# A change to a kernel

A Trainium2 kernel in raw Bass. Each change is traced through the code before it is run; then its result is given, and at the end why.

## The inputs

The reference program's inputs, by name, type and shape:

~~~text
L0_attn_X: float32 [2, 1024, 128]
L0_attn_Wq: float32 [8, 8]
L0_attn_Wk: float32 [8, 8]
L0_attn_Wv: float32 [8, 8]
L0_attn_Wo: float32 [128, 128]
L0_attn_bo: float32 [128]
L0_ffn_w_gate: float32 [128, 8]
L0_ffn_b_gate: float32 [8]
L0_ffn_W1: float32 [8, 128, 512]
L0_ffn_b1: float32 [8, 512]
L0_ffn_W2: float32 [8, 512, 128]
L0_ffn_b2: float32 [8, 128]
L1_attn_W_attn: float32 [128, 384]
L1_attn_b_attn: float32 [384]
L1_attn_W_proj: float32 [128, 128]
L1_attn_b_proj: float32 [128]
L1_attn_bias_table: float32 [32, 16]
L1_ffn_W_gate: float32 [128, 8]
L1_ffn_b_gate: float32 [8]
L1_ffn_W1: float32 [8, 128, 128]
L1_ffn_b1: float32 [8, 128]
L1_ffn_W2: float32 [8, 128, 128]
L1_ffn_b2: float32 [8, 128]
L2_attn_Wq: float32 [128, 128]
L2_attn_bq: float32 [128]
L2_attn_Wk: float32 [128, 128]
L2_attn_bk: float32 [128]
L2_attn_Wv: float32 [128, 128]
L2_attn_bv: float32 [128]
L2_attn_Wo: float32 [128, 128]
L2_attn_bo: float32 [128]
L2_ffn_w_gate: float32 [352, 128]
L2_ffn_w_up: float32 [352, 128]
L2_ffn_w_down: float32 [128, 352]
L3_attn_ln_w: float32 [128]
L3_attn_ln_b: float32 [128]
L3_attn_Wh: float32 [128, 512]
L3_attn_bh: float32 [512]
L3_attn_Wqk: float32 [128, 128]
L3_attn_bqk: float32 [128]
L3_attn_qk_w: float32 [4, 128]
L3_attn_qk_b: float32 [4, 128]
L3_attn_rel_table: float32 [32]
L3_attn_Wout: float32 [256, 128]
L3_attn_bout: float32 [128]
L3_ffn_attn_mask: bool [512, 512]
L3_ffn_Wg: float32 [128, 16]
L3_ffn_Wq: float32 [16, 128, 64]
L3_ffn_bq: float32 [16, 64]
L3_ffn_Wkv: float32 [16, 128, 128]
L3_ffn_bkv: float32 [16, 128]
L3_ffn_Wo: float32 [16, 64, 128]
L3_ffn_bo: float32 [128]
L3_ffn_ln_g: float32 [128]
L3_ffn_ln_b: float32 [128]
~~~

## The kernel

This version passes the check below. Parts that the changes do not touch are left out, as marked.

~~~python
from contextlib import ExitStack
import numpy as np
import concourse.bass as bass
from concourse import mybir
F32 = mybir.dt.float32
BF16 = mybir.dt.bfloat16
I32 = mybir.dt.int32
ALU = mybir.AluOpType
ACT = mybir.ActivationFunctionType
AX = mybir.AxisListType
P = 128
BATCH = 2
SEQ = 1024
TOK = BATCH * SEQ
NT = TOK // P
BT = SEQ // P
HEADS = 16
HD = P // HEADS
PARTS = 3
CHUNKS = 4
CT = NT // CHUNKS
PAIRS = ((0, 0), (0, 1), (0, 2), (1, 0), (1, 1), (2, 0))
NP_ = len(PAIRS)
ROWS = HD * NP_
SROWS = ROWS + 2
VW = 32
QUAD = 4
NQUAD = BATCH * HEADS // QUAD
LN_EPS = 1e-5
NEG = -1e30
BUCKETS = 32
NEAR = 2 * P
HALF = P // 2
REACH = 112
NEARBY = HALF + REACH
EXPERTS = 8
MLP = 4
# ... lines 38 to 44 stand in the diff
    def __init__(self, nc, ctx, eng, name):
        self.eng, self.sem, self.n, self.base = eng, nc.alloc_semaphore(name), 0, None
    def done(self, ins):
        self.n += 1
        ins.then_inc(self.sem, 1)
    def settle(self):
        if self.base is None:
            self.eng.wait_ge(self.sem, self.n)
        else:
            self.eng.wait_ge(self.sem, self.base + self.n)
    def step(self, ins):
        self.done(ins)
        self.settle()
    def enter(self, index, per_turn):
        self.start, self.turn, self.base = self.n, per_turn, index * per_turn
    def leave(self, turns):
        assert self.n - self.start == self.turn, (self.n - self.start, self.turn)
        self.n, self.base = self.start + self.turn * turns, None
def rows_bcast(ap, parts):
    return ap.rearrange("(a n) -> a n", a=1).to_broadcast([parts, ap.shape[0]])
def column(ap):
    return ap.rearrange("(n a) -> n a", a=1)
def front_phase(nc, S, name, layer, xn, loads=None):
    with nc.cleanup_on_exit(), ExitStack() as ctx:
        sb = lambda n, s, d=F32: ctx.enter_context(nc.sbuf_tensor(f"{name}_{n}", s, d))
        sem = lambda n: nc.alloc_semaphore(f"{name}_{n}")
        W = CT * P
        E = EXPERTS
        first = loads is not None
        stats = sb("stats", [P, NT, 6])
        mv = sb("mv", [P, NT, 2])
        std = sb("std", [P, NT])
        rstd = sb("rstd", [P, NT])
        eps = sb("eps", [P, 1])
        full = sb("full", [P, 2, W])
        rest = sb("rest", [P, 2, W])
        parts = sb("parts", [P, 2, 2, PARTS, W], BF16)
        v = S.vo[:, 1:, :].rearrange("p q s -> p (q s)").rearrange("p (b h t c) -> p b h t c", b=BATCH, h=HEADS, t=BT)
# ... lines 83 to 94 left out
        if first:
            ones_row = sb("ones_row", [2, SEQ], BF16)
# ... lines 97 to 107 left out
        def _(pe):
# ... lines 109 to 111 left out
            for c in range(CHUNKS + 1):
# ... lines 113 to 123 left out
                for side in range(2):
# ... lines 125 to 127 left out
                    nc.tensor.matmul(ps[:, j % 3, :], S.wqk[layer][side], S.xnT[:, k * W:(k + 1) * W],
# ... lines 129 to 131 left out
                for i in range(CT):
                    t = CT * k + i
                    last = nc.tensor.matmul(pv[:, k % 2, i * P:(i + 1) * P], S.xnT[:, t * P:(t + 1) * P],
                                            S.wv[layer], start=True, stop=True)
                last.then_inc(v_proj, 1)
                if first:
                    for i in range(CT):
                        t = CT * k + i
                        last = nc.tensor.matmul(gp[:, t * E:(t + 1) * E], S.xnT[:, t * P:(t + 1) * P],
# ... lines 141 to 152 left out
        def _(act):
# ... lines 154 to 163 left out
            def middle(j):
                act.wait_ge(rest_ready, j + 1)
                nc.scalar.copy(parts[:, j // 2 % 2, j % 2, 1, :], rest[:, j % 2, :]).then_inc(mid_ready, 1)
# ... lines 167 to 169 left out
            for c in range(CHUNKS + 1):
                if c < CHUNKS:
                    act.wait_ge(turned, c + 1)
                    nc.scalar.copy(S.xnT[:, c * W:(c + 1) * W], tp[:, c % 2, :]).then_inc(copied, 1)
# ... lines 174 to 195 left out
            if first:
# ... lines 197 to 199 left out
                nc.scalar.copy(total[:], tp[:, 0, 0:P]).then_inc(total_kept, 1)
        @block.vector
        def _(dve):
# ... lines 203 to 230 left out
            def values(k):
# ... lines 232 to 236 left out
                src = pv[:, k % 2, :].rearrange("p (t h d) -> p h t d", h=HEADS, d=HD)
                if layer == 0:
                    nc.vector.tensor_copy(to, src).then_inc(v_done, 1)
                else:
                    nc.vector.tensor_tensor(to, src, S.bv[:].rearrange("p (h d) -> p h d", h=HEADS).unsqueeze(2)
                                            .to_broadcast([P, HEADS, CT, HD]), ALU.add).then_inc(v_done, 1)
# ... lines 243 to 308 left out
        def _(sp):
            if first:
# ... lines 311 to 314 left out
                for jj in range(2):
                    sp.dma_start(S.b_still[64 * jj + ROWS:64 * jj + SROWS].rearrange("r b p t -> r (b p) t"),
                                 ones_row[:].unsqueeze(1).to_broadcast([2, 4, SEQ])).then_inc(ones_loaded, 16)
            for k in range(CHUNKS):
                to = S.stack[k // 2, :, :, :, k % 2 * W:(k % 2 + 1) * W]
                for side in range(2):
                    sp.wait_ge(split, 2 * k + side + 1)
                    for at, n in ((0, 3), (3, 2), (5, 1)):
                        part = 0 if side else (0, 3, 5).index(at)
                        src = parts[:, k % 2, side, part:part + (n if side else 1), :]
                        sp.dma_start(to[:, at:at + n, side, :], src.to_broadcast([P, n, W])
# ... lines 326 to 330 left out
def unit_columns(unit, causal):
    return (512 * unit[2], min(512 * (unit[2] + 1), (unit[1] + 1) * P)) if causal else (0, SEQ)
# ... lines 333 to 336 left out
    before = np.cumsum([0] + cost * 3) / total
# ... lines 338 to 344 left out
def project_tile(nc, S, layer, t, out):
    BQ = HEADS // QUAD
# ... lines 347 to 354 left out
def load_inverses(eng, S, inverses):
    return eng.dma_start(inverses[:], bass.AP(S.inverse_dram.tensor, 0, [[SEQ, QUAD], [0, VW], [1, SEQ]]))
def divide_heads(nc, S, q, inverses):
    return nc.gpsimd.tensor_tensor(S.vo[:, q, :], S.vo[:, q, :], inverses[:], ALU.mult)
def attention_phase(nc, S, name, causal, loads=(), weights=None, sort=False):
# ... lines 360 to 364 left out
    LATE, TURN = uses.index("late"), uses.index("turn")
    PAIR_END = [uses.index((pr, BT - 1, 1 if causal else 0, 1)) + 1 for pr in range(2)]
    NM, WIDE = (4, 512) if causal else (2, SEQ)
# ... lines 368 to 374 left out
    tiles_from = NQUAD * USES + (2 if sort else 1)
    tile_every = (starts[0] - (tiles_from - NQUAD * USES)) // BT
    A_DMA, B_DMA = (96, 176) if causal else (64, 112)
    AROWS, BROWS = (ROWS + BT, SROWS + BT) if causal else (ROWS, SROWS)
    COLS = HALF if causal else P
    assert G % 2 == 0 and starts[0] < USES + LATE
    with nc.cleanup_on_exit(), ExitStack() as ctx:
        sb = lambda n, s, d=F32: ctx.enter_context(nc.sbuf_tensor(f"{name}_{n}", s, d))
        sem = lambda n: nc.alloc_semaphore(f"{name}_{n}")
        slot_v = sb("slot_v", [P, 2, QUAD, BT, VW])
        if causal:
            bias_a = sb("bias_a", [P, 2, NEARBY], BF16)
            bias_b = sb("bias_b", [P, 2, 2, PARTS, NEARBY], BF16)
        probs = sb("probs", [P, 2, QUAD, 512])
        negmax = sb("negmax", [P, 2, 2 * BT])
        negmax2 = sb("negmax2", [P, 2 * BT])
        if weights is not None:
            blocks = weights.shape[1] // FP4 // 2
            fp4_tmp = {n: sb(n, [P, blocks * FP4]) for n in ("u", "magic")}
            fp4_tmp.update({n: sb(n, [P, blocks]) for n in ("inv", "big")})
        sums, inverse = (sb(n, [P, VW]) for n in ("sums", "inverse"))
        inverses = sb("inverses", [P, SEQ])
        sums_loaded, inverted, inverse_stored, inverses_loaded, divided, biased = (
            sem(n) for n in ("sums_loaded", "inverted", "inverse_stored", "inverses_loaded", "divided", "biased"))
        mparts = sb("mparts", [2 * BT, 2, 2, P], BF16)
        mbank = ctx.enter_context(nc.psum_tensor(f"{name}_mbank", [P, NM, WIDE], F32))
        ebank = ctx.enter_context(nc.psum_tensor(f"{name}_ebank", [P, NE, 512], F32))
        acc = ctx.enter_context(nc.psum_tensor(f"{name}_acc", [P, 512], F32))
        a_loaded = [sem(f"a_loaded{pr}") for pr in range(2)]
        b_loaded = [sem(f"b_loaded{buf}") for buf in range(2)]
        rows_loaded = [sem(f"rows_loaded{pr}") for pr in range(2)]
        zeroed, late_loaded, m_full, m_empty, combined, part_ready, e_full, p_full, p_empty, acc_empty = (
            sem(n) for n in ("zeroed", "late_loaded", "m_full", "m_empty", "combined", "part_ready",
                             "e_full", "p_full", "p_empty", "acc_empty"))
        if sort:
            W = P + NEAR
            spare = S.xn[:].rearrange("p t c -> p (t c)")
            table = spare[0:BUCKETS + 1, 0:2 * W]
# ... lines 413 to 421 stand in the diff
            rows_cleared, expert_loaded, rows_sorted, sorted_loaded = (
                sem(n) for n in ("rows_cleared", "expert_loaded", "rows_sorted", "sorted_loaded"))
        block = ctx.enter_context(nc.Block())
        a_src = S.stack_heads.rearrange("(q pr jj) r (s t) -> pr jj s q r t", pr=2, jj=2, s=2)
        b_src = S.stack_heads.rearrange("(q pr jj) r (s t) -> jj s q r pr t", pr=2, jj=2, s=2)
        @block.sync
        def _(sp):
            def load_a(q, pr, only=(0, 1)):
                for jj in only:
                    for s, dst in enumerate((S.a_still[64 * jj:64 * jj + ROWS, pr, :],
                                             S.a_moving[64 * jj:64 * jj + ROWS, pr, :])):
                        sp.dma_start(dst, a_src[pr, jj, s][bass.ds(q, 1)].rearrange("o r t -> (o r) t")
                                     ).then_inc(a_loaded[pr], 16)
                    if causal:
                        sp.dma_start(bias_a[64 * jj:64 * (jj + 1), pr, :], S.hankel(q * QUAD + (2 * pr + jj), PARTS)
                                     ).then_inc(a_loaded[pr], 16)
            def load_b(q, buf):
                for jj in range(2):
                    src = [b_src[jj, s][bass.ds(q, 1)].rearrange("o r pr t -> (o r) pr t") for s in range(2)]
                    for h in range(2):
                        sp.dma_start(S.b_moving[64 * jj:64 * jj + ROWS, buf, h], src[0][:, :, 512 * h:512 * (h + 1)]
                                     ).then_inc(b_loaded[buf], 16)
                    sp.dma_start(S.b_still[64 * jj:64 * jj + ROWS, buf], src[1]).then_inc(b_loaded[buf], 16)
                sp.dma_start(slot_v[:, buf].rearrange("p j t c -> p (j t c)"),
                             S.vo[:, bass.ds(q + 1, 1), :].rearrange("p o c -> p (o c)")).then_inc(b_loaded[buf], 16)
                if causal:
                    for j in range(QUAD):
                        sp.dma_start(bias_b[64 * (j % 2):64 * (j % 2 + 1), buf, j // 2],
                                     S.hankel(q * QUAD + j, None)).then_inc(b_loaded[buf], 16)
            def load_rows(q, h):
                for jj in range(2):
                    for i in range(2):
                        row = 64 * jj + ROWS + i
                        sp.dma_start(S.b_moving[row:row + 1, q % 2, h],
                                     mparts[8 * jj:8 * (jj + 1), h, i, :]).then_inc(rows_loaded[h], 16)
            def load_masks():
                keys = lambda n: mask16[:, 0:1, :].to_broadcast([BT, n, SEQ])
                queries = lambda h: mask16[:, 1:2, 512 * h:512 * (h + 1)].to_broadcast([BT, 2, 512])
                sp.wait_ge(masks_ready, 1)
                for jj in range(2):
                    a, b = (slice(64 * jj + n, 64 * jj + n + BT) for n in (ROWS, SROWS))
                    sp.dma_start(S.a_moving[a], keys(2)).then_inc(masks_stored, 16)
                    sp.dma_start(S.a_still[a], mask16[:, 1:2, :].to_broadcast([BT, 2, SEQ])).then_inc(masks_stored, 16)
                    sp.dma_start(S.b_still[b].rearrange("r b p t -> r (b p) t"), keys(4)).then_inc(masks_stored, 16)
                    for buf in range(2):
                        for h in range(2):
                            sp.dma_start(S.b_moving[b, buf, h], queries(h)).then_inc(masks_stored, 16)
            ahead = starts[0] >= PAIR_END[0]
            load_a(0, 0, (0,))
            load_a(0, 1)
            load_b(0, 0)
            load_b(1, 1)
            if sort:
                sp.dma_start(table, S.buckets).then_inc(table_loaded, 16)
                sp.dma_start(rel[0:BUCKETS, :], S.bias_table).then_inc(table_loaded, 16)
            for q in range(NQUAD):
                if q:
                    sp.wait_ge(m_empty, NM + q * USES + (LATE + 1))
                    load_rows(q - 1, 1)
                if q > 1 and ahead:
                    sp.wait_ge(p_empty, (q - 1) * G + 2)
                    load_b(q, q % 2)
                sp.wait_ge(m_empty, NM + q * USES + (TURN + 1))
                load_rows(q, 0)
                if q + 1 == NQUAD:
                    break
                if q and not ahead:
                    sp.wait_ge(p_empty, q * G + 2)
                    load_b(q + 1, (q + 1) % 2)
                for pr in range(2):
                    sp.wait_ge(m_full, q * USES + PAIR_END[pr])
                    load_a(q + 1, pr)
            sp.wait_ge(m_empty, NM + NQUAD * USES + 1)
            load_rows(NQUAD - 1, 1)
            if sort:
# ... lines 497 to 503 stand in the diff
        def _(pool):
            if loads:
                pool.wait_ge(m_full, USES)
            for dst, src in loads:
                pool.dma_start(dst, src).then_inc(late_loaded, 16)
# ... lines 509 to 515 stand in the diff
                    nc.gpsimd.indirect_dma_start(
                        out=S.sorted_dram, out_offset=bass.IndirectOffsetOnAxis(ap=S.slot[:, t:t + 1], axis=0),
                        in_=S.xr[:, t, :], in_offset=None).then_inc(rows_sorted, 16)
                pool.wait_ge(rows_sorted, 16 * NT)
                pool.dma_start(S.sorted[:], S.sorted_dram.rearrange("(b p) c -> p b c", p=P)).then_inc(sorted_loaded, 16)
            if loads:
                pool.wait_ge(late_loaded, 16 * len(loads))
            nc.gpsimd.tensor_tensor(S.x[:], S.x[:], S.b_row[:, layer, :].unsqueeze(1).to_broadcast([P, NT, P]), ALU.add
                                    ).then_inc(biased, 1)
# ... lines 525 to 532 stand in the diff
                load_inverses(pool, S, inverses).then_inc(inverses_loaded, 16)
                pool.wait_ge(inverses_loaded, 16 * (q + 1))
                divide_heads(nc, S, q, inverses).then_inc(divided, 1)
                pool.wait_ge(divided, q + 1)
            if sort:
                pool.wait_ge(sorted_loaded, 16)
                pool.wait_ge(expert_loaded, 16 * AHEAD)
        @block.tensor
        def _(pe):
            def transpose_maxima(n, units_done, quads_done, h):
                pe.wait_ge(m_empty, max(NM + units_done, n + 1))
                if quads_done and causal:
                    pe.wait_ge(combined, quads_done)
                bank = n % NM
                nc.tensor.transpose(mbank[0:2 * BT, bank, 0:P], negmax[:, h, :], S.ident[:]).then_inc(m_full, 1)
            def a_use(q, use):
                bank = (q * USES + use) % NM
                if uses[use] in ("late", "turn"):
                    late = uses[use] == "late"
                    transpose_maxima(q * USES + use, q * USES + (use - 2), q if late else 0, 1 if late else 0)
                    yield
                    return
                pr, qt, k, jj = uses[use]
                if (qt, jj) == (0, 0):
                    pe.wait_ge(a_loaded[pr], q * A_DMA + A_DMA)
                pe.wait_ge(m_empty, q * USES + (use + 1))
                left, right = unit_columns(uses[use], causal)
                rows, mine = slice(64 * jj, 64 * jj + AROWS), slice(64 * jj, 64 * (jj + 1))
                turn = S.anti[mine, 64 * (1 - jj):64 * (2 - jj)]
                for lo in range(left, right, 512):
                    hi = min(lo + 512, right)
                    at = [qt * P + COLS * c for c in range(P // COLS)]
                    near = [(max(n - REACH, lo), min(n + HALF, hi)) if causal else (0, 0) for n in at]
                    for c, (first, end) in enumerate(near):
                        last = nc.tensor.matmul(mbank[COLS * c:COLS * (c + 1), bank, lo - left:hi - left],
                                                S.a_still[rows, pr, at[c]:at[c] + COLS], S.a_moving[rows, pr, lo:hi],
# ... lines 569 to 577 left out
            def scores(q, g, j, buf):
# ... lines 579 to 595 left out
                for part in range(PARTS if near else 0):
                    for c in range(2):
                        at = kt * P + HALF * c - 512 * h
                        first, end = max(at, 0), min(at + NEARBY, 512)
                        if first < end:
                            last = nc.tensor.matmul(ebank[HALF * c:HALF * (c + 1), s % NE, first:end], turn,
                                                    bias_b[mine, buf, pr, part, first - at:end - at],
                                                    start=False, stop=part == PARTS - 1)
# ... lines 604 to 646 left out
            def first_pass(n, end):
                for n in range(n, end):
                    if n < NQUAD * USES:
                        yield from a_use(n // USES, n % USES)
                    elif n == NQUAD * USES:
                        transpose_maxima(n, n, NQUAD, 1)
                    elif n == NQUAD * USES + 1 and sort:
# ... lines 654 to 657 left out
            def projected(t):
                n = tiles_from + t
                pe.wait_ge(m_empty, NQUAD * USES + max(t + 2, NM + 1))
                if sort and t == 0:
                    pe.wait_ge(bias_parts, 6)
                pe.wait_ge(divided, BATCH * 2)
                project_tile(nc, S, layer, t, mbank[:, n % NM, 0:P]).then_inc(m_full, 1)
            def bias_rows():
                pe.wait_ge(table_loaded, 32)
                pe.wait_ge(rel_filled, 1)
                pe.wait_ge(m_empty, NQUAD * USES + 2)
                for side in range(2):
                    last = nc.tensor.matmul(mbank[0:HEADS, 1, 512 * side:512 * side + W], rel,
                                            table[:, side * W:(side + 1) * W], start=True, stop=True)
# ... lines 672 to 675 left out
            for q in range(NQUAD):
                turn(q)
            values(NQUAD - 1, G - 1, (NQUAD - 1) % 2)
        @block.scalar
        def _(act):
            for s, dst in enumerate((S.a_still[64:64 + ROWS, 0, :], S.a_moving[64:64 + ROWS, 0, :])):
                act.dma_start(dst, a_src[0, 1, s, 0]).then_inc(a_loaded[0], 16)
            if causal:
                act.dma_start(bias_a[64:P, 0, :], S.hankel(1, PARTS)).then_inc(a_loaded[0], 16)
            nc.scalar.preload_act_table(ACT.Exp)
            act.sem_inc(p_full, NE)
            act.sem_inc(acc_empty, 1)
            def copy_out(n):
                q, h = divmod(n, 2)
                end = max(g for g in range(G) if groups[g][0] == h)
                act.wait_ge(p_empty, q * G + (end + 3))
                nc.scalar.copy(S.vo[:, q, 512 * h:512 * (h + 1)], acc[:]).then_inc(acc_empty, 1)
            for q in range(NQUAD):
                for g, (h, kt) in enumerate(groups):
                    act.wait_ge(p_empty, q * G + (g + 1))
                    for j in range(QUAD):
                        s = g * QUAD + j
                        act.wait_ge(e_full, q * STEPS + (s + 1))
                        if kt == 0 and j == 3 and q + h:
                            copy_out(2 * q + h - 1)
                        nc.scalar.activation(probs[:, g % 2, j, lows[g]:512], ebank[:, s % NE, lows[g]:512],
                                             ACT.Exp).then_inc(p_full, 1)
            copy_out(2 * NQUAD - 1)
        @block.vector
        def _(dve):
            dve.sem_inc(m_empty, NM)
            nc.vector.memset(negmax[:], 0.0).then_inc(zeroed, 1)
            if sort:
                nc.vector.memset(rel[BUCKETS:BUCKETS + 1, :], 1.0).then_inc(rel_filled, 1)
            dve.wait_ge(zeroed, 1)
            def split(index, number, loads, bank, h):
                dve.wait_ge(m_full, index)
                if loads is not None:
                    dve.wait_ge(rows_loaded[h], loads)
                src = mbank[0:2 * BT, bank, 0:P]
                nc.vector.tensor_copy(mparts[:, h, 0, :], src).then_inc(part_ready, 1)
                dve.wait_ge(part_ready, number)
                nc.vector.tensor_tensor(mparts[:, h, 1, :], src, mparts[:, h, 0, :],
                                        ALU.subtract).then_inc(m_empty, 1)
            def invert(q):
                dve.wait_ge(sums_loaded, 16 * (q + 1))
# ... lines 722 to 729 stand in the diff
                    elif what == "turn":
                        split(index, q * 2 + 2, q * 64 if loaded else None, (index - 1) % NM, 0)
                    else:
                        pr, qt, k, jj = what
                        dve.wait_ge(m_full, index)
                        at = jj * BT + pr * HTILES + qt % HTILES
                        to = negmax2 if k else negmax[:, qt // HTILES, :]
                        left, right = unit_columns(what, causal)
                        nc.vector.tensor_reduce(to[:, at:at + 1], mbank[:, (index - 1) % NM, 0:right - left],
                                                AX.X, ALU.max, negate=True).then_inc(m_empty, 1)
                if causal:
                    dve.wait_ge(m_empty, NM + (q + 1) * USES)
                    nc.vector.tensor_tensor(negmax[:, 1, :], negmax[:, 1, :], negmax2[:], ALU.min
                                            ).then_inc(combined, 1)
            for q in range(NQUAD):
                quad(q, q >= 1, q >= 2)
            split(NQUAD * USES + 1, NQUAD * 2 + 1, NQUAD * 64 - 64, NQUAD * USES % NM, 1)
            if sort:
                dve.wait_ge(m_full, NQUAD * USES + 2)
                nc.vector.tensor_copy(brow, mbank[0:HEADS, 1, 0:W]).then_inc(bias_parts, 1)
                dve.wait_ge(bias_parts, 1)
                nc.vector.tensor_copy(bparts[:, 0, :], brow).then_inc(bias_parts, 1)
                dve.wait_ge(bias_parts, 2)
                nc.vector.tensor_tensor(brow2, brow, bparts[:, 0, :], ALU.subtract).then_inc(bias_parts, 1)
                dve.wait_ge(bias_parts, 3)
                nc.vector.tensor_copy(bparts[:, 1, :], brow2).then_inc(bias_parts, 1)
                dve.wait_ge(bias_parts, 4)
                nc.vector.tensor_tensor(bparts[:, 2, :], brow2, bparts[:, 1, :], ALU.subtract
                                        ).then_inc(bias_parts, 1)
                nc.vector.tensor_copy(bparts[:, 3, :], mbank[0:HEADS, 1, 512:512 + W]).then_inc(bias_parts, 1)
                dve.wait_ge(late_loaded, 16 * len(loads))
                nc.vector.tensor_copy(S.anti[:], S.anti32[:]).then_inc(scaled, 1)
                nc.vector.tensor_scalar(S.bqk[:, 0:1], S.bqk_raw[:, 0:1], 1.0 / np.sqrt(HD), None, ALU.mult
                                        ).then_inc(scaled, 1)
                nc.vector.tensor_copy(S.bqk[:, 1:2], S.bqk_raw[:, 1:2]).then_inc(scaled, 1)
                for at, by in ((0, 1.0), (2, 1.0 / GROUP), (4, 1.0), (6, 1.0 / GROUP)):
                    nc.vector.tensor_scalar(S.aff3[:, at:at + 2], S.aff3_raw[:, at:at + 2], by, None, ALU.mult
                                            ).then_inc(scaled, 1)
                for e in range(EXPERTS):
                    nc.vector.memset(S.falling[:, e:e + 1], float(EXPERTS - e)).then_inc(scaled, 1)
                dve.wait_ge(scaled, 7 + EXPERTS)
            if weights is not None:
                own = Order(nc, ctx, dve, f"{name}_dve")
# ... lines 773 to 782 stand in the diff
            dve.wait_ge(m_empty, NM + NQUAD * USES + 1 + BT)
def fetch_expert(nc, S, b):
    return nc.gpsimd.indirect_dma_start(
        out=S.expert[:, b % AHEAD, :], out_offset=None, in_=S.expert_rows,
        in_offset=bass.IndirectOffsetOnAxis(ap=S.expert_at[:, b:b + 1], axis=0))
def experts_and_projection(nc, S, name):
    BETWEEN = [9, 12, 15, 18]
    with nc.cleanup_on_exit(), ExitStack() as ctx:
        sb = lambda n, s, d=F32: ctx.enter_context(nc.sbuf_tensor(f"{name}_{n}", s, d))
        sem = lambda n: nc.alloc_semaphore(f"{name}_{n}")
        xT = sb("xT", [P, 2, P])
        hid = sb("hid", [P, 2, MLP, P])
        raw = sb("raw", [P, 2, P])
        y = sb("y", [P, 3, P])
        token = sb("token", [P, NB], I32)
        sums, inverse = (sb(n, [P, VW]) for n in ("sums", "inverse"))
        inverses = sb("inverses", [P, SEQ])
        back = S.vo[:, 0:TOK // SEQ, :].rearrange("p q s -> p (q s)").rearrange("p (t c) -> p t c", c=P)
        bank = lambda n, k: ctx.enter_context(nc.psum_tensor(f"{name}_{n}", [P, k, 512], F32))
        tp, hp, yp = bank("tp", 1), bank("hp", 2), bank("yp", 1)
        pr = bank("pr", 2)
        (turned, x_ready, h_full, h_done, y_full, raw_ready, y_ready, tokens_ready, summed,
         sums_loaded, inverted, inverse_stored, inverses_loaded, divided, product, added) = (
            sem(n) for n in ("turned", "x_ready", "h_full", "h_done", "y_full", "raw_ready", "y_ready",
                             "tokens_ready", "summed", "sums_loaded", "inverted", "inverse_stored",
                             "inverses_loaded", "divided", "product", "added"))
        expert_loaded = [sem(f"expert_loaded{i}") for i in range(AHEAD)]
        sent = [sem(f"sent{i}") for i in range(3)]
        returned = [sem(f"returned{i}") for i in range(4)]
        block = ctx.enter_context(nc.Block())
        weights = lambda b: S.expert[:, b % AHEAD, :]
        hidden_w = lambda b, m: weights(b)[:, m * P:(m + 1) * P]
        out_w = lambda b, m: weights(b)[:, (MLP + m) * P:(MLP + m + 1) * P]
        bias1 = lambda b, m: weights(b)[:, 2 * MLP * P + m:2 * MLP * P + m + 1]
        bias2 = lambda b: weights(b)[:, 2 * MLP * P + MLP:ERW]
        @block.tensor
        def _(pe):
# ... lines 820 to 823 left out
            def hidden(b):
                pe.wait_ge(x_ready, b + 1)
                if b >= AHEAD:
                    pe.wait_ge(expert_loaded[b % AHEAD], 16 * (b // AHEAD))
# ... lines 828 to 841 left out
            def project(i):
                if i >= 2:
                    pe.wait_ge(added, i - 1)
                if i == 0:
                    pe.wait_ge(divided, 1)
# ... lines 847 to 861 left out
        def _(act):
            def relu(b):
# ... lines 864 to 866 left out
                if b >= AHEAD:
                    act.wait_ge(expert_loaded[b % AHEAD], 16 * (b // AHEAD))
# ... lines 869 to 878 left out
        def _(dve):
            nc.vector.tensor_copy(token[:], S.sorted[:, :, P + 1]).then_inc(tokens_ready, 1)
            def take(b):
                dve.wait_ge(turned, b + 1)
                if b >= 2:
                    dve.wait_ge(h_full, b - 1)
                nc.vector.tensor_copy(xT[:, b % 2, :], tp[:, 0, 0:P]).then_inc(x_ready, 1)
            def project(i):
                dve.wait_ge(product, i + 1)
                nc.vector.tensor_tensor(S.x[:, BT + i, :], pr[:, i % 2, 0:P], S.x[:, BT + i, :], ALU.add
                                        ).then_inc(added, 1)
            def result(b):
                dve.wait_ge(y_full, b + 1)
                if b >= 2:
                    dve.wait_ge(y_ready, b - 1)
                nc.vector.tensor_tensor(raw[:, b % 2, :], yp[:, 0, 0:P], bias2(b), ALU.add).then_inc(raw_ready, 1)
                dve.wait_ge(raw_ready, b + 1)
                if b >= 3:
                    dve.wait_ge(sent[b % 3], 16 * (b // 3))
                nc.vector.tensor_scalar(y[:, b % 3, :], raw[:, b % 2, :], S.sorted[:, b, P:P + 1], None,
                                        ALU.mult).then_inc(y_ready, 1)
            take(0)
            take(1)
            dve.wait_ge(sums_loaded, 16)
            nc.vector.reciprocal(inverse[:], sums[:]).then_inc(inverted, 1)
            for b in range(NB):
                if b + 2 < NB:
                    take(b + 2)
                if b in BETWEEN:
                    project(BETWEEN.index(b))
                result(b)
            for i in range(CT, BT):
                project(i)
            dve.wait_ge(added, BT)
            for i in range(4):
                dve.wait_ge(returned[i], 16)
                part = slice(i * NT // 4, (i + 1) * NT // 4)
                nc.vector.tensor_tensor(S.x[:, part, :], S.x[:, part, :], back[:, part, :], ALU.add).then_inc(summed, 1)
# ... lines 917 to 924 stand in the diff
                nc.gpsimd.indirect_dma_start(
                    out=S.spread_dram, out_offset=bass.IndirectOffsetOnAxis(ap=token[:, b:b + 1], axis=0),
# ... lines 927 to 932 stand in the diff
            sp.wait_ge(inverted, 1)
            store_inverses(sp, S, inverse).then_inc(inverse_stored, 16)
            sp.wait_ge(inverse_stored, 16)
            load_inverses(sp, S, inverses).then_inc(inverses_loaded, 16)
            for i in range(3):
                sp.wait_ge(sent[i], 16 * ((NB - 1 - i) // 3 + 1))
            for i in range(4):
                part = slice(i * NT // 4, (i + 1) * NT // 4)
                sp.dma_start(back[:, part, :],
                             S.spread_dram[0:TOK].rearrange("(t p) c -> p t c", p=P)[:, part, :]
                             ).then_inc(returned[i], 16)
            for i in range(4):
                sp.wait_ge(returned[i], 16)
def moe_phase(nc, S, name, w_gate, gate_bias, w1, b1, w2, b2):
    CH = 512
    CT = CH // P
    NC = TOK // CH
    HB = 3
    PROJECT = [10, 13]
    E = EXPERTS
    pairs = [(c, e) for c in range(NC) for e in range(E)]
    with nc.cleanup_on_exit(), ExitStack() as ctx:
        sb = lambda n, s, d=F32: ctx.enter_context(nc.sbuf_tensor(f"{name}_{n}", s, d))
        sem = lambda n: nc.alloc_semaphore(f"{name}_{n}")
        logit, tie, pick, left, pick2, w = (
            sb(n, [P, NT, E]) for n in ("logit", "tie", "pick", "left", "pick2", "w"))
        mx = sb("mx", [P, 4, NT])
        wT = sb("wT", [P, P])
        wE = sb("wE", [E, TOK])
        hid = sb("hid", [P, 2, CH])
        sums, inverse = (sb(n, [P, VW]) for n in ("sums", "inverse"))
        inverses = sb("inverses", [P, SEQ])
        gp = ctx.enter_context(nc.psum_tensor(f"{name}_gp", [P, 512], F32))
        bp = ctx.enter_context(nc.psum_tensor(f"{name}_bp", [P, 512], F32))
        hp = ctx.enter_context(nc.psum_tensor(f"{name}_hp", [P, HB, 512], F32))
        yp = ctx.enter_context(nc.psum_tensor(f"{name}_yp", [P, 2, 512], F32))
        pr = ctx.enter_context(nc.psum_tensor(f"{name}_pr", [P, 512], F32))
        sums_loaded, inverted, inverse_stored, inverses_loaded, divided, product, projected = (
            sem(n) for n in ("sums_loaded", "inverted", "inverse_stored", "inverses_loaded", "divided", "product",
# ... lines 972 to 978 left out
        def _(pe):
            for t in range(NT):
                last = nc.tensor.matmul(gp[:, t * E:(t + 1) * E], S.xnT[:, t * P:(t + 1) * P], w_gate,
                                        start=True, stop=True)
            last.then_inc(gated, 1)
            def hidden(i):
# ... lines 985 to 987 left out
                nc.tensor.matmul(hp[:, i % HB, :], w1[:, e, :], S.xnT[:, c * CH:(c + 1) * CH],
# ... lines 989 to 1007 left out
            def project(k):
                if k:
                    pe.wait_ge(projected, k)
                else:
                    pe.wait_ge(divided, 1)
# ... lines 1013 to 1037 left out
        def _(pool):
            pool.wait_ge(inverses_loaded, 16)
            divide_heads(nc, S, NQUAD - 1, inverses).then_inc(divided, 1)
            pool.wait_ge(divided, 1)
        @block.sync
        def _(sp):
            gather_sums(sp, S, NQUAD - 1, sums).then_inc(sums_loaded, 16)
# ... lines 1045 to 1047 left out
            load_inverses(sp, S, inverses).then_inc(inverses_loaded, 16)
# ... lines 1049 to 1126 left out
def second_phase(nc, S, name):
# ... lines 1128 to 1131 left out
    W = CT * P
    HALF = NT * P // 2
    with nc.cleanup_on_exit(), ExitStack() as ctx:
        sb = lambda n, s, d=F32: ctx.enter_context(nc.sbuf_tensor(f"{name}_{n}", s, d))
        sem = lambda n: nc.alloc_semaphore(f"{name}_{n}")
# ... lines 1137 to 1141 left out
        expo = sb("expo", [P, 2, 2, W])
        relu = sb("relu", [P, 2, 2, W])
        z = sb("z", [P, 2, W])
# ... lines 1145 to 1147 left out
        state = sb("state", [P, BATCH, P + HEADS])
        total = sb("total", [P, BATCH])
        raw = sb("raw", [P, P])
        den = sb("den", [P, 2, G, HEADS])
        rden = sb("rden", [P, 2, G, HEADS])
# ... lines 1153 to 1164 left out
        tmp = {"u": sb("u", [P, HALF]), "magic": sb("magic", [P, HALF])}
        tmp.update({n: sb(n, [P, HALF // FP4]) for n in ("inv", "big")})
# ... lines 1167 to 1183 left out
        chunk = lambda c: slice(c * W, (c + 1) * W)
# ... lines 1185 to 1187 left out
        def _(pe):
# ... lines 1189 to 1215 left out
            def project(c):
# ... lines 1217 to 1219 left out
                nc.tensor.matmul(lq[:, 0, :], S.wot[:, 0, :], S.xnT[:, chunk(c)], start=True, stop=True
# ... lines 1221 to 1223 left out
                for i in range(CT):
                    last = nc.tensor.matmul(lq[:, 1, tile(i)], S.xnT[:, tile(CT * c + i)], S.wot[:, 1, :],
# ... lines 1226 to 1229 left out
                for i in range(CT):
                    last = nc.tensor.matmul(yv[:, 0, tile(i)], S.xnT[:, tile(CT * c + i)], S.wot[:, 2, :],
# ... lines 1232 to 1243 left out
            def attend(g):
# ... lines 1245 to 1248 left out
                for t in range(G * g, G * g + G):
                    at = t % G * (P + HEADS)
                    last = nc.tensor.matmul(lq[:, g % 2, at:at + P + HEADS], qT[:, tile(t)], state[:, t // BT, :],
# ... lines 1252 to 1332 left out
        def _(act):
# ... lines 1334 to 1340 left out
            def take_x(c):
                nc.scalar.copy(S.xnT[:, chunk(c)], tp[:, take("x", c), :]).then_inc(tp_empty, 1)
# ... lines 1343 to 1355 left out
            def value(c):
                act.wait_ge(v_full, c + 1)
                nc.scalar.copy(v[:, CT * c:CT * (c + 1), 0:P], yv[:, 0, :].rearrange("p (t c) -> p t c", c=P)
                               ).then_inc(v_ready, 1)
            def take_xq(c):
                nc.scalar.copy(xqT[:, chunk(c)], tp[:, take("xq", c), :]).then_inc(tp_empty, 1)
            def take_y(g):
# ... lines 1363 to 1365 left out
                nc.scalar.copy(yT[:, g % 2].rearrange("p t c -> p (t c)"), yv[:, 0, 0:G * P]).then_inc(y_copied, 1)
# ... lines 1367 to 1371 left out
            def take_h(t):
# ... lines 1373 to 1376 left out
                nc.scalar.copy(hT[0:FC[2][1], t % 2, :, :].rearrange("p j c -> p (j c)"), b[0:FC[2][1], 0, 0:3 * P])
                nc.scalar.copy(hT[FC[2][1]:P, t % 2, 0:2, :].rearrange("p j c -> p (j c)"), b[FC[2][1]:P, 0, 0:2 * P]
                               ).then_inc(h_copied, 1)
            for i in range(2):
                nc.scalar.copy(wgu[:, i, :], tp[:, take("w", i), 0:3 * P]).then_inc(tp_empty, 1)
            b = take("w", 2)
            nc.scalar.copy(wd[0:FC[2][1], :, :].rearrange("p j c -> p (j c)"), tp[0:FC[2][1], b, 0:3 * P])
            nc.scalar.copy(wd[FC[2][1]:P, 0:2, :].rearrange("p j c -> p (j c)"), tp[FC[2][1]:P, b, 0:2 * P]
# ... lines 1385 to 1409 left out
        def _(pool):
# ... lines 1411 to 1415 left out
            for i in range(2):
                pool.wait_ge(xu_ready, i + 1)
                nc.gpsimd.tensor_tensor(fp4_wide(xq[:, i * HALF:(i + 1) * HALF]), fp4_wide(tmp["u"][:]),
# ... lines 1419 to 1426 left out
        def _(dve):
# ... lines 1428 to 1459 left out
            def keys(b):
                dve.wait_ge(kv_full, b + 1)
                own.step(V.tensor_copy(total[:, b:b + 1], kp[:, 0, P:P + 1]))
                own.done(V.tensor_tensor(state[:, b, P:P + HEADS], S.head_of[:],
                                         total[:, b:b + 1].to_broadcast([P, HEADS]), ALU.mult))
# ... lines 1465 to 1469 left out
            src = lambda i: S.xn[:].rearrange("p t c -> p (t c)")[:, i * HALF:(i + 1) * HALF]
# ... lines 1471 to 1488 left out
            def average(g):
                dve.wait_ge(o_full, g + 1)
                o = lq[:, g % 2, 0:G * (P + HEADS)].rearrange("p (t c) -> p t c", t=G)
                V.tensor_scalar(den[:, g % 2], o[:, :, P:P + HEADS], 1e-6, None, ALU.max).then_inc(den_ready, 1)
# ... lines 1493 to 1497 left out
                V.tensor_tensor(y[:, g % 2].rearrange("p t (h d) -> p t h d", d=HD),
                                o[:, :, 0:P].rearrange("p t (h d) -> p t h d", d=HD),
                                rden[:, g % 2].unsqueeze(3).to_broadcast([P, G, HEADS, HD]), ALU.mult
# ... lines 1501 to 1557 left out
def third_phase(nc, S, name, out):
    with nc.cleanup_on_exit(), ExitStack() as ctx:
        sb = lambda n, s, d=F32: ctx.enter_context(nc.sbuf_tensor(f"{name}_{n}", s, d))
        sem = lambda n: nc.alloc_semaphore(f"{name}_{n}")
        W = CT * P
# ... lines 1563 to 1574 left out
        qk = sb("qk", [P, 2, W])
# ... lines 1576 to 1600 left out
        chunk = lambda c: slice(c * W, (c + 1) * W)
# ... lines 1602 to 1616 left out
        def _(pe):
# ... lines 1618 to 1635 left out
            def project_in(c):
                pe.wait_ge(z_copied, c + 1)
                for j in range(3):
# ... lines 1639 to 1642 left out
                    nc.tensor.matmul(pq[:, i % 2, :], w, S.xnT[:, chunk(c)], start=True, stop=True).then_inc(pq_full, 1)
# ... lines 1644 to 1648 left out
                    for t in range(2):
                        last = nc.tensor.matmul(pv[:, i % 2, t * HIDDEN:(t + 1) * HIDDEN],
                                                S.xnT[:, tile(2 * i + t)], S.wh3[:, 0:HIDDEN], start=True, stop=True)
# ... lines 1652 to 1715 left out
        def _(act):
# ... lines 1717 to 1723 left out
            def take_z(c):
                i = place["z", c]
                act.wait_ge(tp_full, i + 1)
                nc.scalar.activation(S.xnT[:, chunk(c)], tp[:, i % 2, :], ACT.Identity, bias=S.ln3[:, 1:2],
# ... lines 1728 to 1759 left out
            for t in range(NT):
                if t % BT < BT - 1:
# ... lines 1762 to 1765 left out
                    nc.scalar.copy(state[:, n % 2, :], pst[:, 0, 0:HIDDEN]).then_inc(st_ready, 1)
# ... lines 1767 to 1874 left out
def tile_masks():
    i = np.arange(SEQ)
    mine = i[None, :] // P == np.arange(BT)[:, None]
    second = i[None, :] % P >= HALF
# ... lines 1879 to 1891 left out
    same = (i[:, None] // GROUP == i[None, :] // GROUP) & (i[:, None] <= i[None, :])
    earlier = i[:, None] // GROUP < i[None, :] // GROUP
# ... lines 1894 to 1965 left out
def network(nc, I, out, layers=(0, 1, 2, 3)):
    with ExitStack() as ctx:
        sb = lambda n, s, d=F32: ctx.enter_context(nc.sbuf_tensor(n, s, d))
        S = Store()
        S.x = sb("x", [P, NT, P])
        S.xn = sb("xn", [P, NT, P])
        S.xnT = sb("xnT", [P, TOK])
        S.ident = sb("ident", [P, P])
        S.anti32 = sb("anti32", [P, P])
        S.anti = sb("anti", [P, P], BF16)
        S.b_row = sb("b_row", [P, 6, P])
        S.b2col = sb("b2col", [P, 1])
        S.same_head = sb("same_head", [P, P])
        S.head_of = sb("head_of", [P, HEADS])
        S.wfp = sb("wfp", [P, 6 * P + 352])
        S.bqk_raw = sb("bqk_raw", [P, 2])
        S.bqk = sb("bqk", [P, 2])
        S.wt0 = sb("wt0", [P, 3, P])
        S.wot = sb("wot", [P, 4, P])
        S.gate_w = sb("gate_w", [P, 2, EXPERTS])
        S.gate_b = sb("gate_b", [P, 2, EXPERTS])
        S.falling = sb("falling", [P, EXPERTS])
        S.b1 = sb("b1", [P, EXPERTS])
        S.ranks = sb("ranks", [P, 3 * P + 2 * EXPERTS + NT + NB])
        S.slot = sb("slot", [P, NT], I32)
        S.expert_at = sb("expert_at", [P, NB], I32)
        S.b2_1 = sb("b2_1", [EXPERTS, P])
        S.w_dram = nc.dram_tensor("w_rows", (EXPERTS, TOK), F32).ap()
        S.quad_mask = sb("quad_mask", [P, 2, P])
        S.lin_mask = sb("lin_mask", [P, P])
        S.table3 = sb("table3", [BUCKETS, 2 * P])
        S.rel3 = sb("rel3", [BUCKETS, 1])
        S.wh3 = sb("wh3", [P, 4 * P])
        S.wqk3 = sb("wqk3", [P, P])
        S.wo3 = sb("wo3", [P, 2, P])
        S.bh3 = sb("bh3", [P, HIDDEN])
        S.col3 = sb("col3", [P, 3])
        S.ln3 = sb("ln3", [P, 2])
        S.row3 = sb("row3", [P, 3, P])
        S.aff3_raw = sb("aff3_raw", [P, 8])
        S.aff3 = sb("aff3", [P, 8])
        S.row3_dram = nc.dram_tensor("row3_dram", (1, 2 * P), F32).ap()
        S.bv = S.b_row[:, 2, :]
        stack = nc.dram_tensor("stack", (BATCH, P, NP_, 2, SEQ), BF16)
        S.trow = nc.dram_tensor("trow", (BATCH * HEADS, PARTS + 1, P + NEAR), BF16)
        S.stack = stack.ap()
        S.stack_heads = S.stack.rearrange("b (h d) n s t -> (b h) (d n) (s t)", h=HEADS)
        def hankel(n, part):
            at = S.trow.ap()[bass.ds(n, 1)].offset
            W = P + NEAR
            if part is None:
                return bass.AP(S.trow, at + P - HALF, [[1, HALF], [W, PARTS], [1, NEARBY]])
            return bass.AP(S.trow, at + part * W + NEAR - NEARBY, [[1, HALF], [1, NEARBY]])
        S.hankel = hankel
        first_half = ctx.enter_context(ExitStack())
        early = lambda n, s, d=F32: first_half.enter_context(nc.sbuf_tensor(n, s, d))
        S.vo = early("vo", [P, NQUAD + 1, SEQ])
        S.a_still = early("a_still", [P, 2, SEQ], BF16)
        S.a_moving = early("a_moving", [P, 2, SEQ], BF16)
        S.b_still = early("b_still", [P, 2, 2, SEQ], BF16)
        S.b_moving = early("b_moving", [P, 2, 2, 2, 512], BF16)
        S.wa1 = early("wa1", [P, 3 * P])
        S.inverse_dram = nc.dram_tensor("inverses", (QUAD * SEQ,), F32).ap()
        S.heads_out = early("heads_out", [P, 2, HEADS // QUAD, P])
        S.sorted_dram = nc.dram_tensor("sorted_rows", (NB * P, ROW), F32).ap()
        S.spread_dram = nc.dram_tensor("spread_rows", (TOK + NB * P, P), F32).ap()
        S.expert_rows = I["expert_rows"]
        S.empty_rows = I["empty_rows"]
        S.w1_1 = early("w1_1", [P, EXPERTS, P])
        S.w2_1 = early("w2_1", [P, EXPERTS, 1, P])
        layer0 = ctx.enter_context(ExitStack())
        mine = lambda n, s, d=F32: layer0.enter_context(nc.sbuf_tensor(n, s, d))
        S.xr = mine("xr", [P, NT, ROW])
        S.expert = mine("expert", [P, AHEAD, ERW])
        S.sorted = mine("sorted", [P, NB, ROW])
        S.wqk = [[S.wt0[:, 0, :], S.wt0[:, 1, :]], [S.wa1[:, 0:P], S.wa1[:, P:2 * P]]]
        S.wv = [S.wt0[:, 2, :], S.wa1[:, 2 * P:3 * P]]
        S.buckets, S.bias_table, S.tile_masks = I["buckets"], I["L1_attn_bias_table"], I["tile_masks"]
        if 0 in layers:
            front_phase(nc, S, "s0", 0, S.xr, I)
            attention_phase(nc, S, "a0", False, late_loads(S, I), sort=True)
# ... lines 2047 to 2059 left out
def kernel(**inputs):
# ... lines 2061 to 2072 left out
    given["head_of"] = np.ascontiguousarray(np.repeat(np.eye(HEADS, dtype=np.float32), HD, axis=0))
# ... lines 2074 to 2077 left out
    qkv0 = np.zeros((HEADS, HD, 3, HEADS, HD), np.float32)
    for i, n in enumerate("qkv"):
        w = turned(f"L0_attn_W{n}")
        for h in range(HEADS):
            qkv0[h, :, i, h, :] = w
    given["qkv0"] = qkv0.reshape(P, 3, P)
    heads_out = np.zeros((QUAD, VW, 2, HEADS // QUAD, P), np.float32)
    for i, w in enumerate((turned("L0_attn_Wo"), np.asarray(given.pop("L1_attn_W_proj")))):
        heads_out[:, 0:HD, i] = w.reshape(HEADS // QUAD, QUAD, HD, P).transpose(1, 2, 0, 3)
    given["heads_out"] = heads_out.reshape(P, 2, HEADS // QUAD, P)
# ... lines 2088 to 2090 left out
    given["same_head"] = np.ascontiguousarray(np.kron(np.eye(HEADS), np.ones((HD, HD))).astype(np.float32))
# ... lines 2092 to 2095 left out
    out = nc.dram_tensor("out_x", (BATCH, SEQ, P), F32, kind="ExternalOutput").ap()
# ... lines 2097 to 2099 left out
~~~

## The check

Each version is built for the chip and then run in the instruction-level simulator with its race detector on. The run must end, and the outputs must be finite and agree with the reference within bounds. A version can fail by a data race, a semaphore race, a deadlock, NaN or inf, wrong values, a read of memory that it has not written, or a refusal by the build. The simulator fills memory that was never written with NaN and refuses most reads of bytes that still belong to an earlier tile.

## Change 1, to the kernel above

~~~diff
--- before.py
+++ after.py
@@ -38,7 +38,7 @@
 NB = (TOK + EXPERTS * (P - 1)) // P
 ROW = P + 2
 ERW = 2 * MLP * P + MLP + P
-AHEAD = 6
+AHEAD = 8
 MAGIC = 1.5 * 2.0 ** 23
 LATENCY = {False: 0.14, True: 0.16}
 class Order:
@@ -413,9 +413,9 @@
             rel = spare[0:BUCKETS + 1, 2 * W:2 * W + HEADS]
             brow = spare[0:HEADS, 3 * W:4 * W]
             brow2 = spare[0:HEADS, 4 * W:5 * W]
-            bparts = sb("bparts", [HEADS, PARTS + 1, W], BF16)
-            mask32 = S.xnT[0:BT, :].rearrange("b (i s) -> b i s", i=2)
-            mask16 = sb("mask16", [BT, 2, SEQ], BF16)
+            bparts = S.xnT[0:HEADS, 0:2 * W].bitcast(BF16).rearrange("h (n w) -> h n w", n=PARTS + 1)
+            mask32 = S.xnT[HALF:HALF + BT, :].rearrange("b (i s) -> b i s", i=2)
+            mask16 = spare[HALF:HALF + BT, 0:SEQ].bitcast(BF16).rearrange("b (i s) -> b i s", i=2)
             masks_loaded, masks_ready, masks_stored = (sem(n) for n in ("masks_loaded", "masks_ready", "masks_stored"))
             table_loaded, rel_filled, bias_parts, bias_stored, scaled = (
                 sem(n) for n in ("table_loaded", "rel_filled", "bias_parts", "bias_stored", "scaled"))
@@ -497,7 +497,7 @@
                 load_masks()
                 sp.wait_ge(bias_parts, 6)
                 for copy in range(BATCH):
-                    sp.dma_start(S.trow.ap()[copy * HEADS:(copy + 1) * HEADS], bparts[:]).then_inc(bias_stored, 16)
+                    sp.dma_start(S.trow.ap()[copy * HEADS:(copy + 1) * HEADS], bparts).then_inc(bias_stored, 16)
                 sp.wait_ge(bias_stored, 16 * BATCH)
                 sp.wait_ge(masks_stored, 14 * 16)
         @block.gpsimd
@@ -509,7 +509,7 @@
             if sort:
                 pool.dma_start(mask32, S.tile_masks).then_inc(masks_loaded, 16)
                 pool.wait_ge(masks_loaded, 16)
-                nc.gpsimd.tensor_copy(mask16[:], mask32).then_inc(masks_ready, 1)
+                nc.gpsimd.tensor_copy(mask16, mask32).then_inc(masks_ready, 1)
                 pool.dma_start(S.sorted_dram, S.empty_rows).then_inc(rows_cleared, 16)
                 pool.wait_ge(rows_cleared, 16)
                 for t in range(NT):
@@ -525,8 +525,8 @@
             for q in range(NQUAD - 1):
                 pool.wait_ge(acc_empty, 2 * q + 3)
                 gather_sums(pool, S, q, sums).then_inc(sums_loaded, 16)
-                if sort and q < AHEAD:
-                    fetch_expert(nc, S, q).then_inc(expert_loaded, 16)
+                for b in range(2 * q, min(2 * q + 2, AHEAD) if sort else 0):
+                    fetch_expert(nc, S, b).then_inc(expert_loaded, 16)
                 pool.wait_ge(inverted, q + 1)
                 store_inverses(pool, S, inverse).then_inc(inverse_stored, 16)
                 pool.wait_ge(inverse_stored, 16 * (q + 1))
@@ -722,8 +722,10 @@
                 nc.vector.reciprocal(inverse[:], sums[:]).then_inc(inverted, 1)
             def quad(q, loaded, earlier):
                 for use, what in enumerate(uses):
-                    if use == LATE + 2 and q >= 3:
+                    if use == LATE + 2 and q in (3, 4):
                         invert(q - 3)
+                    if use == LATE + 16 and q >= 4:
+                        invert(q - 2)
                     index = q * USES + (use + 1)
                     if what == "late":
                         split(index, q * 2 + 1, q * 64 - 64 if earlier else None, (index - 1) % NM, 1)
@@ -773,10 +775,10 @@
                 for i in range(2):
                     part = weights[:, i * blocks * FP4:(i + 1) * blocks * FP4]
                     own.step(fp4_steps(nc, own, part, part, blocks, fp4_tmp))
-            for q in range(NQUAD - 3, NQUAD - 1):
-                invert(q)
             dve.wait_ge(biased, 1)
             for t in range(BT):
+                if t == 3:
+                    invert(NQUAD - 2)
                 n = tiles_from + t
                 dve.wait_ge(m_full, n + 1)
                 nc.vector.tensor_tensor(S.x[:, t, :], mbank[:, n % NM, 0:P], S.x[:, t, :], ALU.add).then_inc(m_empty, 1)
@@ -917,8 +919,6 @@
             dve.wait_ge(summed, 4)
         @block.gpsimd
         def _(pool):
-            pool.wait_ge(inverses_loaded, 16)
-            divide_heads(nc, S, NQUAD - 1, inverses).then_inc(divided, 1)
             pool.wait_ge(tokens_ready, 1)
             for b in range(NB):
                 pool.wait_ge(y_ready, b + 1)
@@ -927,6 +927,9 @@
                     in_=y[:, b % 3, :], in_offset=None).then_inc(sent[b % 3], 16)
                 if b + AHEAD < NB:
                     fetch_expert(nc, S, b + AHEAD).then_inc(expert_loaded[b % AHEAD], 16)
+                if b == 5:
+                    pool.wait_ge(inverses_loaded, 16)
+                    divide_heads(nc, S, NQUAD - 1, inverses).then_inc(divided, 1)
         @block.sync
         def _(sp):
             gather_sums(sp, S, NQUAD - 1, sums).then_inc(sums_loaded, 16)
~~~

### Trace

1. The diff in order.
- AHEAD goes 6 to 8: `S.expert`, the `expert_loaded` lists, and the `b + AHEAD`, `b % AHEAD` indices.
- `bparts` moves to `S.xnT[0:16, 0:768]`, `mask32` to `S.xnT[64:72]`, and `mask16` to `spare[64:72, 0:1024]` (`S.xn`).
- Two uses drop `[:]`: the trow store and the Pool copy.
- Expert fetches: two per quad.
- `invert` calls are moved inside `quad` and into the tile loop.
- Experts phase: the last `divide_heads` moves from the head of Pool's program to b == 5.

2. Space. ERW = 1024+4+128 = 1156, so one slot is 4624 B and growth is 9248 B. In a0, `bparts` (4*384*2 = 3072) and `mask16` (4096) leave, so the net is +2080. Sum of a0:
- The permanent tensors, from `x` to `aff3`, give about 48,000 plus `bh3` (at most about 1 KiB, since two HIDDEN blocks share a bank).
- First-half tensors: vo 36864, a_still and a_moving 8192, b_still and b_moving 16384, wa1 1536, heads_out 4096, w1_1 and w2_1 8192, together 75264.
- Layer 0 tensors: xr 8320, expert 36992, sorted 11960, together 57272.
- Phase tensors: slot_v 8192, probs 16384, negmax and negmax2 192, sums and inverse 256, inverses 4096, mparts 1024, together 30144.

The total is about 210,900 to 211,700. The Trainium skill's SBUF page gives about 208 KiB usable, so about 1 to 2 KB remain for padding. It fits, tightly. In s0 the printed tensors come to about 204,000, leaving near 9 KB for those in the omitted lines; that total cannot be formed.

3. Shapes of the views. `S.xnT[0:16, 0:768]` as BF16 is 1536 elements = 4*384, which matches `n=PARTS + 1`. `spare[64:72, 0:1024]` as BF16 is 2048 = 2*1024. `mask32` is 8 partitions of 2048 floats. The later uses `mask16[:, 0:1, :]` and `bparts[:, 0, :]` slice views, as `table` and `brow` already are.

4. Do the views collide? In `S.xn`, `table` holds partitions 0..32, columns 0..767; `rel` columns 768..783; `brow` and `brow2` partitions 0..15, columns 1152..1919. `mask16` is on partitions 64..71, disjoint from all. In `S.xnT`, `bparts` is on 0..15 and `mask32` on 64..71. The old `mask32` on partitions 0..7 would have met `bparts`; the move to HALF separates them. HALF is the global 64 here, because `attention_phase` shows no local one.

5. Who writes and reads them? The Pool queue loads `mask32`, waits 16, copies, and increments `masks_ready`; SP waits for it before `load_masks`. SP then waits `masks_stored, 14 * 16`: per jj 3+4 = 7 stores, 14 in all. `bparts` is written by DVE before `bias_parts` reaches 6, then stored and waited for. Printed a0 code has no other reader of `xnT`; the projection helper is partly omitted. The Pool copy stays on partitions 64..71 for input and output. DVE's subtracts take `brow`, `brow2` and `bparts`, all starting at partition 0, so no quadrant mismatch arises.

6. Fetches. q=0 gives 0,1; q=1 gives 2,3; q=3 gives 6,7; q=4 is range(8,8), empty; q=6 is range(12,8), empty. Eight in total, as `16 * AHEAD` wants. With sort False the range ends at 0 and is empty, so the undefined `expert_loaded` is not touched.

7. Inversions by hand. Quad 3: invert(0) at LATE+2. Quad 4: invert(1), then invert(2) at LATE+16. Quads 5, 6, 7: invert(3), (4), (5). Tile loop at t=3: invert(6). Each of 0..6 occurs once and ascending, matching `sums_loaded, 16 * (q + 1)`. Does LATE+16 exist as a use? The non-causal list has 2*8*2+2 = 34 entries and the causal one 2*2*12+2 = 50. The position of "late" is in omitted lines; it carries the previous quad's second half and must precede this quad's, so it lies early and the entry should exist.

8. Can invert(q-2) in quad q stall for ever? Pool needs `acc_empty` 2(q-2)+3, which is `copy_out(2(q-2)+1)`, done by ACT in group 0 of quad q-1, j=3. PE starts that group after (q-1)*USES + starts[0] uses, and the assert gives starts[0] < USES+LATE, so before q*USES+LATE. DVE stops only at LATE+16, with PE allowed NM further. Non-causal has about 34/16, near 2 uses per group; causal about 50/12, near 4. Group 0 of q-1 and the pending `values` of q-2 therefore fit within 16 uses. The exact interleaving is omitted; the margin is wide.

9. Tiles. PE waits `divided` 4 (quads 0..3), which needs invert(3), issued in quad 5. DVE at t=3 waits for `copy_out(13)`, in quad 7 group 0, which begins before NQUAD*USES+LATE. With three tiles done, `m_empty` stands at NQUAD*USES+NM+4 = +6 for NM=2; tile 3 asks +5, tile 4 +6, and tile 5 asks +7 and blocks. Tile 5 lies five `tile_every` steps after tiles_from, past that group's start, so invert(6) can be met. For NM=4 the count is +8 and only tile 7 blocks.

10. Buffer reuse. Pool gathers the next `sums` only after `inverted` for the current one, and DVE rewrites `inverse` only after the next `sums_loaded`, issued after `inverse_stored`. The order survives the moves.

11. Experts phase. Slot b%8 is refetched after `y_ready` b+1, when all users of b are done. `hidden(8)` waits 16 and `hidden(16)` waits 32; slot 0 receives b=8 and b=16, so counts agree. The last fetch is b=14 for 22.

12. Moved divide. At b=5 Pool has `y_ready` 6; `inverses_loaded` comes from SP's chain, needing only DVE's `inverted` before its loop. PE's `project(0)` waits `divided`, and DVE places its partner at b=9, after result(8), so `y_ready` 6 does not depend on it. The divide touches `vo[:, 7]`, while `back` is `vo[:, 0:2]`. No conflict.

13. Forecast: no fault is found. The riskiest new access is `mask16` inside `spare`, closed by its partitions 64..71 against `table`'s 0..32. The residual doubts are the space in s0 and the omitted position of "late". The version is expected to pass.

Verdict before the run: it passes the check (chance of passing: 82 in 100).

### Result

The version failed with a data race.

~~~text
RaceCondition: Serialization hazard (Pool instruction with Q7 core 0 reading SBUF partitions 64-79 then Pool instruction with Q7 core 4 reading SBUF partitions 64-79): the earlier instruction is Pool instruction #54 and engine Pool is only synchronized with Pool instructions through #7 when the current instruction issues; two Q7 cores both reading, or both writing, the same 16 SBUF partitions at the same time can corrupt data and hang the Pool engine (seen on trn2 hardware). Make the Pool engine wait for the earlier instruction's completion before it issues the current one.
Earlier instruction:
I-763 :  PL TensorCopy wait:S[a0_masks_loaded]>=16 out=[dt.bfloat16@xn_set+262144:[[4096, 8], [1, 2048]]] in=[dt.float32@xnT_set+131072:[[2048, 8], [1, 2048]]]  update:S[a0_masks_ready]++1
Current instruction:
I-768 :  PL DMACopy out=[dt.float32@sorted_rows_set:[[130, 2944], [1, 130]]] in=[dt.float32@xr_set:[[2080, 128], [1, 130]], dt.int32@slot_set:[[16, 128], [1, 1]], R[Pool_last_index_766]] queue=qPoolDynamic mode=Copy oob_is_err=True cce_op=AluOpType.bypass single_packet=False ant_dge_precooked=False  update:S[a0_rows_sorted]+=16
~~~

## Trying a fix

The message pairs the earlier Pool instruction #54 (I-763), the `mask16` copy, with the current I-768, the first printed scatter through `S.slot`. The change moved both views to partitions 64 to 71 (`HALF:HALF + BT`). A Pool compute instruction counts its cores from the operand's start partition, so core 0 reads 64-79 for the copy, while core 4 reads them for the 128-partition scatter. Between them Pool waits only for `rows_cleared`, a DMA's semaphore; `masks_ready` is awaited by SP alone, so Pool is synchronized only through #7. At partition 0 each core met its own partitions. Pool must itself wait for the copy. Moving the views back would put `mask32` over `bparts` and `mask16` over `table`. No other printed Pool compute operand starts above partition 0.

~~~diff
--- before.py
+++ after.py
@@ -511,4 +511,5 @@
                 pool.wait_ge(masks_loaded, 16)
                 nc.gpsimd.tensor_copy(mask16, mask32).then_inc(masks_ready, 1)
+                pool.wait_ge(masks_ready, 1)
                 pool.dma_start(S.sorted_dram, S.empty_rows).then_inc(rows_cleared, 16)
                 pool.wait_ge(rows_cleared, 16)
~~~

The copy's own completion increment now holds Pool before the clearing DMA and every scatter, so core 0 has left partitions 64-79 when core 4 reads them. The copy depends only on `masks_loaded`, already awaited, so no cycle arises; the semaphore rises once and SP's wait is unaffected. No space is added. The remaining risk is a fault hidden behind the first, in the moved inversions or the later divide, whose orders were recounted without finding one. Chance of passing: 88 in 100.

The patched version passed the check.

The race is gone and the whole check passes, which also covers the moved inversions and the divide that the forecast left as a risk; the patched version was not run on a chip. The wait cures the fault. It gives up the overlap of the copy with the clearing DMA, which `S.empty_rows` feeds from DRAM. A wait just ahead of the scatter loop should keep that overlap; no run tested it.

## Why change 1 failed

The rule comes from the message: two Q7 cores may not both read, or both write, the same 16 partitions unless Pool waits for the earlier instruction. Before the change one core's own order protected partitions 0-15. The hazard is real on trn2. Whether this program would meet it is not run: the GPSIMD page has each core finish its own share first, and cores 0-1 build descriptors, so `rows_cleared` likely comes after core 0's reads.

The trace in hindsight. The forecast was wrong. Step 5 fell short at "The Pool copy stays on partitions 64..71 for input and output." The sentence is true, but the step drew nothing from it. It tested the copy's data, found its consumer SP waiting for it, and checked quadrants for DVE only. It never asked whether Pool's next instructions needed an order against the copy.

The printed neighbours would have shown the fault: `pool.wait_ge(rows_cleared, 16)` is Pool's only wait between the copy and an indirect DMA whose offsets span 128 partitions. Writing down the core that serves partitions 64-79 in each gives two different cores.

Step 13 repeated the error by closing `mask16` on disjoint bytes alone. The recounted figures in steps 2, 4, 6, 9 and 11 hold, including 2080 bytes of growth, eight fetches and a last fetch at b = 14. The patched version keeps all of those moves and passes.

To carry over. When a Pool compute operand moves to another start partition, recount which Q7 core serves each 16 partitions in it and in the following Pool instructions, index reads of indirect DMAs included. Where the cores differ, look for Pool's own wait on the earlier instruction's completion.
